# A change to a kernel

A Trainium2 kernel in raw Bass. Each change is traced through the code before it is run; then its result is given, and at the end why.

## The inputs

From the reference program:

~~~python
kernel_name = 'mk_gnn_preln_d2_gnn_r32_82bd08'
~~~

The reference program's inputs, by name, type and shape:

~~~text
x: float32 [50000, 128]
src: int32 [50000]
dst: int32 [50000]
edge_attr_64: float32 [50000, 64]
edge_weight: float32 [50000]
node_vec: float32 [50000]
L0_gnn_W0: float32 [128, 128]
L0_gnn_b0: float32 [128]
L0_gnn_W1: float32 [128, 128]
L0_gnn_b1: float32 [128]
L0_gnn_W2: float32 [128, 128]
L0_gnn_b2: float32 [128]
L0_gnn_g0: float32 [128]
L0_gnn_be0: float32 [128]
L0_gnn_g1: float32 [128]
L0_gnn_be1: float32 [128]
L1_gnn_Wt: float32 [1, 64]
L1_gnn_bt: float32 [64]
L1_gnn_Wq1: float32 [128, 128]
L1_gnn_bq1: float32 [128]
L1_gnn_Wk1: float32 [128, 128]
L1_gnn_bk1: float32 [128]
L1_gnn_Wv1: float32 [128, 128]
L1_gnn_bv1: float32 [128]
L1_gnn_We1: float32 [128, 128]
L1_gnn_Wskip1: float32 [128, 128]
L1_gnn_bskip1: float32 [128]
L1_gnn_Wq2: float32 [128, 128]
L1_gnn_bq2: float32 [128]
L1_gnn_Wk2: float32 [128, 128]
L1_gnn_bk2: float32 [128]
L1_gnn_Wv2: float32 [128, 128]
L1_gnn_bv2: float32 [128]
L1_gnn_We2: float32 [128, 128]
L1_gnn_Wskip2: float32 [128, 128]
L1_gnn_bskip2: float32 [128]
~~~

## The kernel

This version passes the check below. Parts that the changes do not touch are left out, as marked.

~~~python
import math
from contextlib import ExitStack
import concourse.bass as bass
from concourse import mybir
F32 = mybir.dt.float32
BF16 = mybir.dt.bfloat16
I32 = mybir.dt.int32
U32 = mybir.dt.uint32
ALU = mybir.AluOpType
ACT = mybir.ActivationFunctionType
AX = mybir.AxisListType
P = 128
NJ = 8
EG = 7
# ... lines 15 to 18 left out
W0COLS = 132
BIG = 1.0e38
ZPARTS = 14
# ... lines 22 to 25 left out
class Steps:
# ... lines 27 to 30 left out
    def mark(self, ins):
        ins.then_inc(self.sem, 1)
        self.k += 1
# ... lines 34 to 39 left out
def fresh_semaphores(nc, st, names, primed=None, gpsimd_dma=()):
    assert len(names) <= len(st.pool)
    nc.gpsimd.sem_clear(range(st.pool[0].num, st.pool[-1].num + 1))
    sems = dict(zip(names, st.pool))
    for name, credit in (primed or {}).items():
        nc.gpsimd.sem_inc(sems[name], credit)
    nc.all_engine_barrier()
    for name in gpsimd_dma:
        sems[name] = st.ctx.enter_context(nc.semaphore(f"{name}_{st.phase}"))
    return sems
def setup_phase(nc, st, a):
    N, E, EC, NR = st.N, st.E, st.EC, st.NR
    full = E // EC
    rest = E - full * EC
    s = fresh_semaphores(nc, st, ["fill", "load", "load2", "zero", "step", "diag", "bc", "diag2", "tri", "msgpad"])
    with ExitStack() as ctx:
        sb = lambda n, sh, d=F32: ctx.enter_context(nc.sbuf_tensor(n, sh, d))
        dst_i = sb("dst_i", [P, EC], I32)
        zeros = st.zeros
        next_i = sb("next_i", [P, 1], I32)
        nextf = sb("nextf", [P, 1])
        lastf = sb("lastf", [P, EC])
        tmp = sb("tmp", [P, EC])
# ... lines 63 to 66 left out
        block = ctx.enter_context(nc.Block())
        n_w = 0
        @block.gpsimd
        def _(pool):
            nc.gpsimd.memset(zeros[:, :], 0.0).then_inc(s["fill"], 1)
# ... lines 72 to 87 left out
        def _(sp):
            nonlocal n_w
            plain = [(st.w[0], a["L0_gnn_W0"]), (st.w[1], a["L0_gnn_W1"]), (st.w[2], a["L0_gnn_W2"])]
            for c in range(2):
                for j, name in enumerate(("Wk", "Wv", "Wq", "Wskip")):
                    plain.append((st.w4[:, c, j * P:(j + 1) * P], a[f"L1_gnn_{name}{c + 1}"]))
                    bias = a[f"L1_gnn_b{name[1:]}{c + 1}"]
                    plain.append((st.b4[:, c, j * P:(j + 1) * P],
                                  bias.rearrange("(o n) -> o n", o=1).broadcast_to([P, P])))
                plain.append((st.we[:, c * P:(c + 1) * P], a[f"L1_gnn_We{c + 1}"]))
            for layer in range(3):
                plain.append((st.b0[:, layer, :],
                              a[f"L0_gnn_b{layer}"].rearrange("(o n) -> o n", o=1).broadcast_to([P, P])))
            for j, name in enumerate(("g0", "be0", "g1", "be1")):
                plain.append((st.gb[:, j:j + 1], a[f"L0_gnn_{name}"].rearrange("(n o) -> n o", o=1)))
            TD = st.TD
            plain.append((st.wt[:, :], a["L1_gnn_Wt"].broadcast_to([P, TD])))
            plain.append((st.bt[:, :], a["L1_gnn_bt"].rearrange("(o n) -> o n", o=1).broadcast_to([P, TD])))
            for dst, src in plain:
                sp.dma_start(dst if isinstance(dst, bass.AP) else dst[:, :], src).then_inc(s["load"], 16)
            n_w = st.n_plain = len(plain)
            sp.wait_ge(s["fill"], 11)
            edge_lists = [(st.src_i, a["src"]), (dst_i, a["dst"]), (st.ew, a["edge_weight"])]
            for tile, flat in edge_lists:
                sp.dma_start(tile[0:full, :],
                             flat[0:full * EC].rearrange("(p t) -> p t", t=EC)).then_inc(s["load2"], 16)
                sp.dma_start(tile[full:full + 1, 0:rest],
                             flat[full * EC:E].rearrange("(o t) -> o t", o=1)).then_inc(s["load2"], 16)
            with nc.allow_non_contiguous_dma(reason="one element per partition"):
                sp.dma_start(next_i[0:full, :],
                             a["dst"][EC:EC + (full - 1) * EC + 1:EC].rearrange("(p o) -> p o", o=1)
                             ).then_inc(s["load2"], 16)
            G, tail = st.NGROUPS - 1, st.TAILP
            nvv = st.nv[:, :].rearrange("p (g j) -> p g j", j=NJ)
            sp.dma_start(nvv[:, 0:G, :],
                         a["node_vec"][0:G * P * NJ].rearrange("(g p j) -> p g j", p=P, j=NJ)
                         ).then_inc(s["load2"], 16)
            sp.dma_start(nvv[0:tail, G, :],
                         a["node_vec"][G * P * NJ:N].rearrange("(p j) -> p j", j=NJ)).then_inc(s["load2"], 16)
            sp.wait_ge(s["load"], 16 * n_w)
            sp.wait_ge(s["load2"], 16 * 9)
        @block.scalar
        def _(act):
            act.dma_start(st.msg[0:E, :].rearrange("(p r) d -> p (r d)", p=16),
                          a["edge_attr_64"].rearrange("(p r) d -> p (r d)", p=16),
                          max_dma_last_dim=32768).then_inc(st.filled, 16)
            act.wait_ge(s["fill"], 11)
# ... lines 135 to 148 stand in the diff
            chain.start(0)
            def link(ins):
                chain.mark(ins)
                chain.wait(dve)
            dve.wait_ge(s["load2"], 16 * 9)
            dve.wait_ge(s["load"], 16 * st.n_plain)
            link(nc.vector.tensor_copy(st.dstf[:, :], dst_i[:, :]))
            link(nc.vector.tensor_copy(nextf[:, :], next_i[:, :]))
            link(nc.vector.memset(st.cont[:, 0:1], 0.0))
            link(nc.vector.tensor_tensor(st.cont[:, 1:EC], st.dstf[:, 1:EC], st.dstf[:, 0:EC - 1], ALU.is_equal))
            link(nc.vector.memset(st.contn[:, EC - 1:EC], 0.0))
            link(nc.vector.tensor_scalar(st.contn[:, 0:EC - 1], st.cont[:, 1:EC], 1.0, None, ALU.mult))
            link(nc.vector.tensor_tensor(lastf[:, 0:EC - 1], st.dstf[:, 0:EC - 1], st.dstf[:, 1:EC], ALU.not_equal))
            link(nc.vector.tensor_tensor(lastf[:, EC - 1:EC], st.dstf[:, EC - 1:EC], nextf[:, :], ALU.not_equal))
            link(nc.vector.tensor_scalar(tmp[:, :], lastf[:, :], -float(NO_NODE), float(NO_NODE),
                                         ALU.mult, ALU.add))
            link(nc.vector.tensor_tensor(tmp[:, :], tmp[:, :], st.dstf[:, :], ALU.add))
            link(nc.vector.tensor_copy(st.sidx_i[:, :], tmp[:, :]))
            link(nc.vector.tensor_scalar(tmp[:, :], st.dstf[:, :], float(N - 1), None, ALU.min))
            link(nc.vector.tensor_copy(st.qidx_i[:, :], tmp[:, :]))
            link(nc.vector.tensor_scalar(st.pen[:, :], st.cont[:, :], BIG, -BIG, ALU.mult, ALU.add))
            link(nc.vector.tensor_scalar(st.penn[:, :], st.contn[:, :], BIG, -BIG, ALU.mult, ALU.add))
            first, last = st.dstf[:, 0:1], st.dstf[:, EC - 1:EC]
            link(nc.vector.tensor_scalar(st.in_first[:, :], st.dstf[:, :], first, None, ALU.is_equal))
            link(nc.vector.tensor_scalar(st.in_last[:, :], st.dstf[:, :], last, None, ALU.is_equal))
            link(nc.vector.tensor_tensor(ends[:, 0:1], first, last, ALU.not_equal))
            link(nc.vector.tensor_scalar(st.two_ended[:, :], ends[:, 0:1], 1.0, None, ALU.mult))
            link(nc.vector.tensor_tensor(ends[:, 1:2], ends[:, 0:1], lastf[:, EC - 1:EC], ALU.max))
            link(nc.vector.tensor_scalar(ends[:, 2:3], ends[:, 1:2], -float(NO_NODE), float(NO_NODE),
                                         ALU.mult, ALU.add))
            link(nc.vector.tensor_tensor(ends[:, 3:4], ends[:, 2:3], first, ALU.add))
            link(nc.vector.tensor_copy(st.carry_to[:, :], ends[:, 3:4]))
            link(nc.vector.tensor_copy(st.carry_from[:, :], first))
            dve.wait_ge(s["tri"], 2)
            link(nc.vector.tensor_scalar(diag[:, 0, :], st.ident[:, :], first, None, ALU.mult))
            chain.mark(nc.vector.tensor_scalar(diag[:, 1, :], st.ident[:, :], last, None, ALU.mult))
            dve.sem_inc(s["diag2"], 1)
            chain.wait(dve)
            nc.vector.memset(ends[:, 0:1], 0.0).then_inc(s["diag"], 1)
            dve.wait_ge(s["bc"], 1)
            for m, (row, col) in enumerate(((0, first), (1, first), (0, last), (1, last))):
                link(nc.vector.tensor_scalar(st.same[:, m, :], st.psA[:, 0, row * P:(row + 1) * P], col, None,
                                             ALU.is_equal))
            link(nc.vector.tensor_tensor(st.carry[:, :], st.same[:, 2, :], st.tri[:, :], ALU.mult))
            k3 = slice(0, 3)
            part = lambda m: bits[k3, m, :]
            b4 = st.b4[k3, :, :].rearrange("p c n -> p (c n)")
            link(nc.vector.tensor_copy(part(0), b4))
            link(nc.vector.tensor_tensor(left[k3, :], b4, part(0), ALU.subtract))
            link(nc.vector.tensor_copy(part(1), left[k3, :]))
            link(nc.vector.tensor_tensor(left[k3, :], left[k3, :], part(1), ALU.subtract))
            link(nc.vector.tensor_copy(part(2), left[k3, :]))
            b3 = st.bias3[k3, :, :].rearrange("p c n -> p (c n)")
            link(nc.vector.tensor_scalar(b3, part(0), st.ident[k3, 0:1], None, ALU.mult))
            for m in (1, 2):
                link(nc.vector.scalar_tensor_tensor(b3, part(m), st.ident[k3, m:m + 1], b3, ALU.mult, ALU.add))
            link(nc.vector.memset(st.ones3[:, :], 1.0))
            link(nc.vector.tensor_scalar(st.pen_same[:, :, :], st.same[:, :, :], BIG, -BIG, ALU.mult, ALU.add))
        @block.tensor
        def _(pe):
            pe.wait_ge(s["diag"], 1)
            nc.tensor.matmul(st.psA[:, 0, 0:P], st.ones[:, :], diag[:, 0, :], start=True, stop=True)
            nc.tensor.matmul(st.psA[:, 0, P:2 * P], st.ones[:, :], diag[:, 1, :],
                             start=True, stop=True).then_inc(s["bc"], 1)
def pipelined(eng, groups, stages, hi=None):
    deepest = max(lag for _, lag in stages)
    lo = -(-deepest // 2)
    hi = groups // 2 if hi is None else hi
    def step(k):
        for body, lag in stages:
            if 0 <= k - lag < groups:
                body(k - lag, (k - lag) % 2, (k - lag) // 2)
    for k in range(2 * lo):
        step(k)
    with eng.Fori(lo, hi) as pair:
        for c in range(2):
            for body, lag in stages:
                d = (c - lag) // 2
                body(2 * pair + (c - lag), (c - lag) % 2, pair + d if d else pair)
    for k in range(2 * hi, groups + deepest):
        step(k)
def node_phase(nc, st, kind, agg=None, add=None, resid=None, bias=None, w=None, wide=None, affine=None,
               stores=(), final=None, first_table=False):
# ... lines 232 to 249 stand in the diff
    ycols = W0COLS if kind == "deg" else P
    grouped = lambda t: t.rearrange("(g p j) d -> p g j d", p=P, j=NJ)
    with ExitStack() as ctx:
        sb = lambda n, sh, d=F32: ctx.enter_context(nc.sbuf_tensor(f"{n}_{st.phase}", sh, d))
        A = sb("A", [P, 2, NJ, acols]) if agg is not None else None
        Y = sb("Y", [P, 2, NJ, ycols]) if add is not None else None
        X = sb("X", [P, 2, NJ, P]) if resid is not None else None
        Z = sb("Z", [P, 2, NJ, P])
        S = sb("S", [P, 2, NJ, P]) if sage else Z
        nrm = sb("nrm", [P, 2, NJ, P]) if norm else Z
        bn = sb("bn", [P, 2, NJ, 6])
# ... lines 261 to 291 stand in the diff
                sp.wait_ge(s["z_out"], g + 1)
                if final.shape[0] == N and isinstance(g, int) and g == G:
                    sp.dma_start(final[G * P * NJ:N, :].rearrange("(p j) d -> p j d", j=NJ),
                                 Z[0:st.TAILP, slot, :, :]).then_inc(z_stored[slot], 16)
                else:
                    dst = grouped(final[0:G * P * NJ, :]) if final.shape[0] == N else grouped(final)
                    sp.dma_start(dst[:, bass.ds(g, 1), :, :].rearrange("p g j d -> p g (j d)"),
                                 Z[:, slot:slot + 1, :, :].rearrange("p g j d -> p g (j d)")
                                 ).then_inc(z_stored[slot], 16)
            def z_retire(g, slot, i):
                sp.wait_ge(z_stored[slot], 16 * (i + 1))
                sp.sem_inc(s["z_free"], 1)
# ... lines 304 to 311 stand in the diff
                    sp.wait_ge(s["y_out_odd"], (g + 1) * (units // 2) + 2)
                else:
                    sp.wait_ge(s["y_out"], (g + 1) * units + 4)
                if first_table:
                    sp.wait_ge(s["nv_put"], g + 1)
                for table, lo, hi in stores:
                    sp.dma_start(grouped(table)[:, bass.ds(g, 1), :, :].rearrange("p g j d -> p (g j) d"),
                                 O[:, slot, :, lo:hi]).then_inc(stored[slot], 16)
# ... lines 320 to 334 stand in the diff
                pool.wait_ge(loaded[slot], 16 * nload * (i + 1))
                if sage:
                    pool.wait_ge(s["taken"], g + 1)
                elif kind == "conv":
                    pool.wait_ge(s["tposed"], g * NJ + NJ)
                elif kind == "first":
                    pool.wait_ge(s["normed"], g * NJ + NJ)
                else:
                    pool.wait_ge(s["z_free"], g + 1)
                if kind == "first":
# ... lines 345 to 351 stand in the diff
                    pool.sem_inc(s["fence"], 1)
                    ins = nc.gpsimd.tensor_tensor(
                        S[:, slot, :, :], S[:, slot, :, :],
                        st.inv[:, bass.ds(g * NJ, NJ)].unsqueeze(2).broadcast_to([P, NJ, P]), ALU.mult)
                ins.then_inc(s["z_ready"], 1)
            pipelined(pool, G + 1, [(body, 0)])
        @block.vector
        def _(dve):
            if first_table:
                for slot in range(2):
                    nc.vector.memset(O[:, slot, :, P + 1:W0COLS], 1.0).then_inc(s["ones"], 1)
                dve.wait_ge(s["ones"], 2)
            chain = Steps(s["step"], (4 if kind == "deg" else 0)
                          + (2 * NJ - 1 if norm else 0))
            chain_b = Steps(s["step_b"], 1)
            bcast = lambda ap: ap.unsqueeze(2).broadcast_to([P, NJ, P])
# ... lines 368 to 378 stand in the diff
                    chain.mark(nc.vector.tensor_scalar(st.inv[:, bass.ds(g * NJ, NJ)], inv[:, slot, :], 1.0, None,
                                                       ALU.mult))
                    chain.wait(dve)
                if sage:
                    dve.wait_ge(s["normed"], g * NJ + NJ)
                    if final is not None:
                        dve.wait_ge(s["z_free"], g + 1)
                    shift = st.b0[:, bias, :].unsqueeze(1).broadcast_to([P, NJ, P])
                    if kind == "deg":
                        nc.vector.tensor_tensor(z, S[:, slot, :, :], bcast(st.inv[:, bass.ds(g * NJ, NJ)]),
                                                ALU.mult).then_inc(s["taken"], 1)
                        dve.wait_ge(s["taken"], g + 3)
                        chain.mark(nc.vector.tensor_tensor(z, z, shift, ALU.add))
                        chain.wait(dve)
                    else:
# ... lines 394 to 400 stand in the diff
                    for j in range(NJ):
                        chain.mark(nc.vector.bn_stats(bn[:, slot, j, :], Z[:, slot, j, :]))
                    chain.wait(dve)
                    dve.sem_inc(s["fence"], 1)
                    for j in range(NJ):
                        ins = nc.vector.bn_aggr(mv[:, slot, j, :], bn[:, slot, j, :])
                        if j < NJ - 1:
                            chain.mark(ins)
                    ins.then_inc(s["stats"], 1)
                    chain.wait(dve)
                chain.end()
            def normalise(g, slot, i):
                chain_b.start(g)
                dve.wait_ge(s["std"], g + 1)
                chain_b.mark(nc.vector.reciprocal(rstd[:, slot, :], std[:, slot, :]))
                chain_b.wait(dve)
                dve.wait_ge(s["tposed"], g * NJ + NJ)
                for j in range(NJ):
                    nc.vector.tensor_scalar(nrm[:, slot, j, :], Z[:, slot, j, :], mv[:, slot, j, 0:1],
                                            rstd[:, slot, j:j + 1], ALU.subtract,
                                            ALU.mult).then_inc(s["normed"], 1)
            def products_out(g, slot, i):
                dve.wait_ge(s["o_free"], g + 1)
                for u in range(0, units, 2):
                    dve.wait_ge(s["y_done"], g * units + u + 1 + 2 * units)
                    nc.vector.tensor_tensor(O[:, slot, u, :], psB[:, u % 4, :], st.b4[:, wide, :],
                                            ALU.add).then_inc(s["y_out"], 1)
            def node_vec_out(g, slot, i):
                dve.wait_ge(s["o_free"], g + 1)
                nc.vector.tensor_scalar(O[:, slot, :, P], st.nv[:, bass.ds(g * NJ, NJ)], 1.0, None,
                                        ALU.mult).then_inc(s["nv_put"], 1)
            stages = [(statistics, 0)] if norm or kind == "final" else []
            if norm:
                stages.insert(0 if kind == "first" else 1, (normalise, 1))
            if first_table:
                stages.append((node_vec_out, 2))
            if wide_n:
                stages.append((products_out, 2 if norm else 0))
            pipelined(dve, G + 1, stages)
        if kind == "final":
            return
        @block.scalar
        def _(act):
            def deviation(g, slot, i):
                act.wait_ge(s["stats"], g + 1)
                act.activation(std[:, slot, :], mv[:, slot, :, 1], ACT.Sqrt,
                               bias=st.eps[:, 0:1]).then_inc(s["std"], 1)
            def features(g, slot, i):
                for half in range(2):
                    act.wait_ge(s["tposed"], g * NJ + (half + 1) * HALF + 2 * NJ)
                    act.wait_ge(s["y_done"], g * units + units)
                    out = hT[:, slot, half * BANK:(half + 1) * BANK]
                    src = psA[:, 2 * slot + half, :]
                    if kind == "conv":
                        ins = act.activation(out, src, ACT.Copy)
                    elif affine is None:
                        ins = act.activation(out, src, ACT.Relu)
                    else:
                        ins = act.activation(out, src, ACT.Relu, scale=st.gb[:, affine:affine + 1],
                                             bias=st.gb[:, affine + 1:affine + 2])
                    ins.then_inc(s["h_ready"], 1)
            def products_out(g, slot, i):
                act.wait_ge(s["o_free"], g + 1)
                for u in range(units):
                    act.wait_ge(s["y_done"], g * units + u + 1 + 2 * units)
                    act.activation(O[:, slot, HALF * u:HALF * (u + 1), 0:P],
                                   psB[:, 2 * slot + u, :].rearrange("p (j d) -> p j d", d=P),
                                   ACT.Copy).then_inc(s["y_out"], 1)
            def odd_products_out(g, slot, i):
                act.wait_ge(s["o_free"], g + 1)
# ... lines 471 to 476 stand in the diff
        @block.tensor
        def _(pe):
            def transposes(g, slot, i):
                if norm:
                    pe.wait_ge(s["normed"], g * NJ + NJ + 2 * NJ)
                else:
                    pe.wait_ge(s["z_ready"], g + 3)
                pe.wait_ge(s["h_ready"], g * 2 + 2)
                for j in range(NJ):
                    nc.tensor.transpose(psA[:, 2 * slot + j // HALF, (j % HALF) * P:(j % HALF + 1) * P],
                                        nrm[:, slot, j, :], st.ident[:, :]).then_inc(s["tposed"], 1)
            def products(g, slot, i):
                for u in range(units):
                    if u % (units // 2) == 0:
                        pe.wait_ge(s["h_ready"], g * 2 + u // (units // 2) + 1 + 4)
                    if wide_n:
                        pe.wait_ge(s["y_out_odd" if u % 2 else "y_out"], g * (units // 2) + u // 2 + 1)
                    else:
                        pe.wait_ge(s["y_out"], g * units + u + 1)
                    if wide_n:
                        odd = u % 2 == 1
                        ins = nc.tensor.matmul(psB[:, u % 4, :], hT[:, slot, u * P:(u + 1) * P],
                                               st.w4[:, wide, :], start=True, stop=not odd)
                        if odd:
                            ins = nc.tensor.matmul(psB[:, u % 4, :], st.ones3[:, :], st.bias3[:, wide, :],
                                                   start=False, stop=True)
                    else:
                        for j in range(HALF):
                            t = u * HALF + j
                            ins = nc.tensor.matmul(psB[:, 2 * slot + u, j * P:(j + 1) * P],
                                                   hT[:, slot, t * P:(t + 1) * P], st.w[w][:, :],
                                                   start=True, stop=True)
                    ins.then_inc(s["y_done"], 1)
            pipelined(pe, G + 1, [(transposes, 0), (products, 1)])
def edge_groups(eng, total, body):
    with eng.Fori(0, total // 2) as i:
        for slot in range(2):
            body(2 * i + slot, slot, i)
def segment_sum_phase(nc, st, table, cols, agg, embed=False, take_rel=False, weighted=None):
    EC, NG = st.EC, st.EC // EG
    TD, MD = st.TD, st.MD
    names = ["idx_copied", "sidx_copied", "fence", "summed", "rel", "start",
             "msg0", "msg1", "step", "ang", "tenc", "tposed", "eat", "e_done", "e_out", "e_st0", "e_st1",
             "v0", "v1", "weighted", "tail",
             "sums_free", "eb_free"]
    primed = dict(summed=2 * EG, sums_free=2, rel=2, weighted=2, tenc=2, ang=2, tposed=2 * EG,
# ... lines 523 to 526 left out
    with ExitStack() as ctx:
        sb = lambda n, sh, d=F32: ctx.enter_context(nc.sbuf_tensor(f"{n}_{st.phase}", sh, d))
# ... lines 529 to 540 left out
        block = ctx.enter_context(nc.Block())
        @block.gpsimd
        def _(pool):
            def gathers(g, slot):
# ... lines 545 to 547 left out
                pool.sem_inc(s["fence"], 1)
# ... lines 549 to 551 left out
                pool.sem_inc(s["fence"], 1)
                for j in range(EG):
                    nc.gpsimd.indirect_dma_start(rows[:, slot, j, :], None, table[:, :],
                                                 bass.IndirectOffsetOnAxis(gidx[:, slot, j:j + 1], 0)
                                                 ).then_inc(rows_in[slot], 16)
            def retire(slot, i):
                pool.wait_ge(scat[slot], 16 * EG * (i + 1))
                pool.sem_inc(s["sums_free"], 1)
            def scatters(g, slot, midway=None):
# ... lines 561 to 564 left out
                pool.sem_inc(s["fence"], 1)
                for j in range(EG):
                    if j == 3 and midway is not None:
                        retire(*midway)
                    nc.gpsimd.indirect_dma_start(agg[:, :], bass.IndirectOffsetOnAxis(sidx[:, slot, j:j + 1], 0),
# ... lines 570 to 592 left out
        def _(dve):
            nc.vector.memset(sums[:, 1, EG - 1, :], 0.0).then_inc(s["start"], 1)
            dve.wait_ge(s["start"], 1)
            chain = Steps(s["step"], 6)
            def body(g, slot, i):
# ... lines 598 to 617 left out
                if embed:
# ... lines 619 to 621 left out
                    chain.mark(nc.vector.tensor_tensor(
# ... lines 623 to 625 left out
                    chain.mark(nc.vector.tensor_tensor(
                        a, a, st.bt[:, :].unsqueeze(1).broadcast_to([P, EG, TD]), ALU.add))
                    chain.wait(dve)
                    chain.mark(nc.vector.tensor_scalar(turn[:, :, :], a, 1.0 / (2 * math.pi), MAGIC,
                                                       ALU.mult, ALU.add))
                    chain.wait(dve)
                    chain.mark(nc.vector.tensor_scalar(turn[:, :, :], turn[:, :, :], MAGIC, None, ALU.subtract))
                    chain.wait(dve)
                    chain.mark(nc.vector.scalar_tensor_tensor(a, turn[:, :, :], -TWO_PI_HI, a, ALU.mult, ALU.add))
                    chain.wait(dve)
                    chain.mark(nc.vector.scalar_tensor_tensor(a, turn[:, :, :], -TWO_PI_LO, a, ALU.mult, ALU.add))
# ... lines 637 to 641 left out
            nc.vector.tensor_copy(st.tail[:, 0:cols], sums[:, 1, EG - 1, :]).then_inc(s["tail"], 1)
# ... lines 643 to 653 left out
        def _(sp):
            def load(g, slot):
                sp.dma_start(EA[:, slot, :, TD:TD + MD],
                             st.msg.rearrange("(p t) d -> p t d", p=P)[:, bass.ds(g * EG, EG), :]
                             ).then_inc(msg_in[slot], 16)
# ... lines 659 to 663 left out
            def load_next_then_store(g, slot):
                sp.wait_ge(s["tposed"], EG * g + EG + 2 * EG)
                load(g + 2, slot)
                store(g, slot)
            def retire(slot, i):
                sp.wait_ge(e_st[slot], 32 * (i + 1))
                sp.sem_inc(s["eb_free"], 1)
            load(0, 0)
            load(1, 1)
# ... lines 673 to 686 left out
        def _(act):
            def body(g, slot, i):
                act.wait_ge(s["ang"], g + 3)
                act.wait_ge(s["tposed"], EG * g + EG)
                act.activation(EA[:, slot, :, 0:TD], ang[:, slot, :, :], ACT.Sin, scale=-1.0,
                               bias=st.half_pi[:, 0:1]).then_inc(s["tenc"], 1)
                for half in range(2):
                    n = (4 if half == 0 else EG - 4) * P
                    act.wait_ge(s["tposed"], EG * g + (4 if half == 0 else EG) + 2 * EG)
# ... lines 696 to 707 left out
        def _(pe):
            def body(g, slot, i):
# ... lines 710 to 712 left out
                for j in range(EG):
                    nc.tensor.transpose(psA[:, 2 * slot + j // 4, (j % 4) * P:(j % 4 + 1) * P],
                                        EA[:, slot, j, :], st.ident[:, :]).then_inc(s["tposed"], 1)
                for b in range(4):
# ... lines 717 to 719 left out
                    for j in range(2 * b, min(2 * b + 2, EG)):
                        ins = nc.tensor.matmul(psB[:, b, (j % 2) * 2 * P:(j % 2 + 1) * 2 * P],
                                               eaT[:, slot, j * P:(j + 1) * P], st.we[:, :],
                                               start=True, stop=True)
                    ins.then_inc(s["e_done"], 1)
            edge_groups(pe, NG, body)
def carry_phase(nc, st, agg, cols):
    s = fresh_semaphores(nc, st, ["c", "sum"], gpsimd_dma=("got", "put"))
    with ExitStack() as ctx:
        row = ctx.enter_context(nc.sbuf_tensor(f"row_{st.phase}", [P, cols], F32))
        block = ctx.enter_context(nc.Block())
        @block.tensor
        def _(pe):
            nc.tensor.matmul(st.psA[:, 0, 0:cols], st.carry[:, :], st.tail[:, 0:cols],
                             start=True, stop=True).then_inc(s["c"], 1)
        @block.gpsimd
        def _(pool):
            nc.gpsimd.indirect_dma_start(row[:, :], None, agg[:, :],
# ... lines 738 to 740 left out
            nc.gpsimd.indirect_dma_start(agg[:, :], bass.IndirectOffsetOnAxis(st.carry_to[:, 0:1], 0),
# ... lines 742 to 749 left out
def score_phase(nc, st, conv):
    EC, NG = st.EC, st.EC // EG
    names = ["idx_copied", "fence", "scored", "v_ready", "step", "e0", "e1", "v_st0", "v_st1", "v_free"]
# ... lines 753 to 756 left out
    with ExitStack() as ctx:
        sb = lambda n, sh, d=F32: ctx.enter_context(nc.sbuf_tensor(f"{n}_{st.phase}", sh, d))
# ... lines 759 to 764 left out
        block = ctx.enter_context(nc.Block())
        @block.gpsimd
        def _(pool):
            def body(g, slot, i):
                pool.wait_ge(s["scored"], g + 1)
                pool.sem_inc(s["fence"], 1)
# ... lines 771 to 774 left out
                pool.sem_inc(s["fence"], 1)
# ... lines 776 to 784 left out
        def _(sp):
            def load(g, slot):
                sp.dma_start(Eb[:, slot, :, :], st.e[conv][:, bass.ds(g * EG, EG), :]).then_inc(e_in[slot], 16)
# ... lines 788 to 790 left out
            def store_then_load(g, slot):
                store(g, slot)
                sp.wait_ge(s["scored"], g + 3)
                load(g + 2, slot)
            def retire(slot, i):
                sp.wait_ge(v_st[slot], 16 * (i + 1))
                sp.sem_inc(s["v_free"], 1)
            load(0, 0)
            load(1, 1)
# ... lines 800 to 813 left out
        def _(dve):
            chain = Steps(s["step"], 3)
            def body(g, slot, i):
# ... lines 817 to 823 left out
                chain.mark(nc.vector.tensor_tensor(k, k, Eb[:, slot, :, :], ALU.add))
                chain.wait(dve)
                chain.mark(nc.vector.tensor_tensor(Q[:, slot, :, :], k, Q[:, slot, :, :], ALU.mult))
                chain.wait(dve)
                chain.mark(nc.vector.tensor_reduce(
                    dots[:, slot, :], Q[:, slot, :, :].rearrange("p t (h c) -> p (t h) c", h=HEADS),
                    AX.X, ALU.add))
# ... lines 831 to 836 left out
def softmax_phase(nc, st):
    EC = st.EC
    s = fresh_semaphores(nc, st, ["step", "d", "m", "e", "x", "t", "u"])
    H = HEADS
    with ExitStack() as ctx:
        sb = lambda n, sh, d=F32: ctx.enter_context(nc.sbuf_tensor(f"{n}_{st.phase}", sh, d))
        fwd = sb("fwd", [P, H, EC])
        seg = sb("seg", [P, H, EC])
# ... lines 845 to 849 left out
        pen_in = sb("pen_in", [P, 2, EC])
        out_of = sb("out_of", [P, 2, EC])
        block = ctx.enter_context(nc.Block())
        inside = (st.in_first, st.in_last)
        @block.vector
        def _(dve):
            chain = Steps(s["step"], 999)
            chain.start(0)
            def link(ins):
                chain.mark(ins)
# ... lines 860 to 865 left out
            for h in range(H):
# ... lines 867 to 871 left out
                link(nc.vector.tensor_scalar(diag[:, H + h, :], st.ident[:, :], seg[:, h, EC - 1:EC], None,
# ... lines 873 to 876 left out
            for side in range(2):
# ... lines 878 to 882 left out
                link(nc.vector.tensor_reduce(both[:, side, :], cand[:, side, :, :], AX.X, ALU.max))
# ... lines 884 to 902 left out
            link(nc.vector.tensor_scalar(part[:, H:2 * H], seg[:, :, EC - 1], st.two_ended[:, 0:1], None,
# ... lines 904 to 921 left out
        def _(pe):
            pe.wait_ge(s["d"], 1)
            for side in range(2):
                for h in range(H):
                    ins = nc.tensor.matmul(st.psA[:, side, h * P:(h + 1) * P], st.ones[:, :],
                                           diag[:, side * H + h, :], start=True, stop=True)
            ins.then_inc(s["m"], 1)
            pe.wait_ge(s["t"], 1)
            for side in range(2):
                for other in range(2):
                    mask = st.same[:, 2 * other + side, :]
                    ins = nc.tensor.matmul(st.psB[:, 0, side * H:(side + 1) * H], mask,
                                           part[:, other * H:(other + 1) * H],
                                           start=(other == 0), stop=(other == 1))
            ins.then_inc(s["u"], 1)
def build(nc, a, out):
    st = State()
    st.N, D = a["x"].shape
    st.E = a["src"].shape[0]
    st.MD = a["edge_attr_64"].shape[1]
    st.TD = a["L1_gnn_Wt"].shape[1]
    assert D == P and st.TD + st.MD == P
    st.NGROUPS = -(-st.N // (P * NJ))
    st.NR = st.NGROUPS * P * NJ
    st.TAILP = (st.N - (st.NGROUPS - 1) * P * NJ) // NJ
    st.EC = -(-st.E // (P * 2 * EG)) * 2 * EG
    assert st.TAILP * NJ == st.N - (st.NGROUPS - 1) * P * NJ and st.NGROUPS % 2 == 1
    assert st.E // st.EC == P - 1 and st.NR < NO_NODE and st.NR == P * st.EC
    EC, NR, N = st.EC, st.NR, st.N
    dram = lambda n, sh: nc.dram_tensor(n, sh, F32, kind="Internal").ap()
    st.msg = dram("msg_padded", [P * EC, st.MD])
    table0 = dram("table0", [NR, W0COLS])
    table1, table2 = dram("table1", [NR, P]), dram("table2", [NR, P])
    st.agg0, st.agg = dram("agg0", [NR, W0COLS]), dram("agg", [NR, P])
    x1 = dram("x1", [NR, P])
    st.kv, st.q, st.skip = dram("kv", [NR, 2 * P]), dram("q", [NR, P]), dram("skip", [NR, P])
    skip2 = dram("skip2", [NR, P])
    st.e = [dram(f"edge_emb{c}", [P, EC, P]) for c in range(2)]
    st.vj = dram("vj", [P, EC, P])
    with ExitStack() as ctx:
        sb = lambda n, sh, d=F32: ctx.enter_context(nc.sbuf_tensor(n, sh, d))
        st.src_i, st.sidx_i, st.qidx_i = sb("src_i", [P, EC], I32), sb("sidx_i", [P, EC], I32), sb("qidx_i", [P, EC], I32)
        st.dstf, st.ew, st.rel = sb("dstf", [P, EC]), sb("ew", [P, EC]), sb("rel", [P, EC])
        st.cont, st.contn, st.pen, st.penn = (sb(n, [P, EC]) for n in ("cont", "contn", "pen", "penn"))
        st.in_first, st.in_last = sb("in_first", [P, EC]), sb("in_last", [P, EC])
        st.nv, st.inv = sb("nv", [P, NR // P]), sb("inv_deg", [P, NR // P])
        st.alpha = sb("alpha", [P, HEADS, EC])
        st.ident, st.tri, st.ones = sb("ident", [P, P]), sb("tri", [P, P]), sb("ones", [P, P])
        st.carry = sb("carry", [P, P])
        st.same, st.pen_same = sb("same", [P, 4, P]), sb("pen_same", [P, 4, P])
        st.tail = sb("tail", [P, W0COLS])
        st.two_ended = sb("two_ended", [P, 1])
        st.carry_to, st.carry_from = sb("carry_to", [P, 1], I32), sb("carry_from", [P, 1], I32)
        st.eps, st.half_pi = sb("eps", [P, 1]), sb("half_pi", [P, 1])
        st.w = [sb(f"w{i}", [P, P]) for i in range(3)]
        st.w4, st.b4 = sb("w4", [P, 2, 4 * P]), sb("b4", [P, 2, 4 * P])
        st.bias3, st.ones3 = sb("bias3", [3, 2, 4 * P], BF16), sb("ones3", [3, P], BF16)
        st.we = sb("we", [P, 2 * P])
        st.b0 = sb("b0", [P, 3, P])
        st.gb = sb("gb", [P, 4])
# ... lines 982 to 988 stand in the diff
        def run(fn, *args, **kw):
            fn(nc, st, *args, **kw)
            nc.all_engine_barrier()
            st.phase += 1
        run(setup_phase, a)
        run(node_phase, "first", resid=a["x"], w=0, stores=[(table0, 0, W0COLS)], first_table=True)
        run(segment_sum_phase, table0, W0COLS, st.agg0, take_rel=True)
        run(carry_phase, st.agg0, W0COLS)
        run(node_phase, "deg", agg=st.agg0, add=table0, bias=0, w=1, affine=0, stores=[(table1, 0, P)])
        run(segment_sum_phase, table1, P, st.agg, embed=True)
        run(carry_phase, st.agg, P)
        run(node_phase, "sage", agg=st.agg, add=table1, bias=1, w=2, affine=2, stores=[(table2, 0, P)])
        run(segment_sum_phase, table2, P, st.agg)
        run(carry_phase, st.agg, P)
        tables = lambda skip: [(st.kv, 0, 2 * P), (st.q, 2 * P, 3 * P), (skip, 3 * P, 4 * P)]
        run(node_phase, "sage", agg=st.agg, add=table2, resid=a["x"], bias=2, wide=0, stores=tables(st.skip),
            final=x1)
        for conv in range(2):
            run(score_phase, conv)
            run(softmax_phase)
            run(segment_sum_phase, None, P, st.agg, weighted=True)
            run(carry_phase, st.agg, P)
            if conv == 0:
                run(node_phase, "conv", agg=st.agg, add=st.skip, wide=1, stores=tables(skip2))
        run(node_phase, "final", agg=st.agg, add=skip2, resid=x1, final=out)
_INS = ["x", "src", "dst", "edge_attr_64", "edge_weight", "node_vec",
        "L0_gnn_W0", "L0_gnn_b0", "L0_gnn_W1", "L0_gnn_b1", "L0_gnn_W2", "L0_gnn_b2",
        "L0_gnn_g0", "L0_gnn_be0", "L0_gnn_g1", "L0_gnn_be1", "L1_gnn_Wt", "L1_gnn_bt",
        "L1_gnn_Wq1", "L1_gnn_bq1", "L1_gnn_Wk1", "L1_gnn_bk1", "L1_gnn_Wv1", "L1_gnn_bv1", "L1_gnn_We1",
        "L1_gnn_Wskip1", "L1_gnn_bskip1", "L1_gnn_Wq2", "L1_gnn_bq2", "L1_gnn_Wk2", "L1_gnn_bk2",
        "L1_gnn_Wv2", "L1_gnn_bv2", "L1_gnn_We2", "L1_gnn_Wskip2", "L1_gnn_bskip2"]
def kernel(**inputs):
    import numpy as _np
    import concourse.bacc as _bacc
    from concourse import mybir as _mybir
    from concourse.bass_utils import run_bass_kernel_spmd as _run
    nc = _bacc.Bacc("TRN2", target_bir_lowering=False, num_devices=1)
    arrays, args = {}, {}
    for name in _INS:
        arr = _np.ascontiguousarray(inputs[name])
        arrays[f"in_{name}"] = arr
        args[name] = nc.dram_tensor(f"in_{name}", arr.shape, _mybir.dt.from_np(arr.dtype), kind="ExternalInput").ap()
    out = nc.dram_tensor("out_0", inputs["x"].shape, F32, kind="ExternalOutput").ap()
    build(nc, args, out)
    r = _run(nc, [arrays], core_ids=[0])
    return r.results[0]["out_0"]
~~~

## The check

Each version is built for the chip and then run in the instruction-level simulator with its race detector on. The run must end, and the outputs must be finite and agree with the reference within bounds. A version can fail by a data race, a semaphore race, a deadlock, NaN or inf, wrong values, a read of memory that it has not written, or a refusal by the build. The simulator fills memory that was never written with NaN and refuses most reads of bytes that still belong to an earlier tile.

## Change 1, to the kernel above

~~~diff
--- before.py
+++ after.py
@@ -135,14 +135,6 @@
             pad = (P * EC - E) * st.MD // 16
             act.dma_start(st.msg[E:P * EC, :].rearrange("(p r) d -> p (r d)", p=16),
                           zeros[0:16, 0:pad]).then_inc(st.filled, 16)
-            n = 0
-            for table, width in ((st.agg0, W0COLS), (st.agg, P)):
-                view = table.rearrange("(p r) d -> p (r d)", p=P)
-                piece = EC * width // ZPARTS
-                for k in range(ZPARTS):
-                    act.dma_start(view[:, k * piece:(k + 1) * piece], zeros[:, 0:piece]).then_inc(st.filled, 16)
-                    n += 1
-            st.fills = n + 2
         @block.vector
         def _(dve):
             chain = Steps(s["step"], 99)
@@ -232,18 +224,19 @@
     N, NR, G = st.N, st.NR, st.NGROUPS - 1
     norm = kind in ("first", "deg", "sage")
     sage = kind in ("deg", "sage")
-    nload = (agg is not None) + (add is not None) + (resid is not None)
+    first = kind == "first"
+    nload = 1 if first else 2
     wide_n = wide is not None
     units = NJ if wide_n else NJ // HALF
     ocols = BANK if wide_n else (W0COLS if first_table else P)
-    names = ["loaded0", "loaded1", "z_ready", "step", "stats", "std", "normed", "tposed", "h_ready", "y_done",
+    names = ["loaded0", "loaded1", "resid0", "resid1", "deg_in", "z_ready", "step", "stats", "std", "normed", "tposed", "h_ready", "y_done",
              "y_out", "nv_put", "stored0", "stored1", "z_out", "z_stored0", "z_stored1", "ones",
              "fence", "o_free", "z_free", "taken", "step_b", "y_out_odd", "z_sum"]
     nst = len(stores)
     primed = dict(z_ready=2, normed=2 * NJ, tposed=2 * NJ, h_ready=4, y_done=2 * units,
                   y_out=2 if wide_n else 4, y_out_odd=2, o_free=2, z_free=2, taken=2)
     s = fresh_semaphores(nc, st, names, primed)
-    loaded = (s["loaded0"], s["loaded1"])
+    loaded, resid_in = (s["loaded0"], s["loaded1"]), (s["resid0"], s["resid1"])
     stored = (s["stored0"], s["stored1"])
     z_stored = (s["z_stored0"], s["z_stored1"])
     acols = W0COLS if kind == "deg" else P
@@ -261,31 +254,23 @@
         mv = sb("mv", [P, 2, NJ, 2])
         std = sb("std", [P, 2, NJ])
         rstd = sb("rstd", [P, 2, NJ])
-        deg1 = sb("deg1", [P, 2, NJ])
+        deg, deg1 = sb("deg", [P, 2, NJ]), sb("deg1", [P, 2, NJ])
         inv = sb("inv", [P, 2, NJ])
         hT = sb("hT", [P, 2, NJ * P]) if kind != "final" else None
         O = sb("O", [P, 2, NJ, ocols]) if kind != "final" else None
         psA, psB = st.psA, st.psB
         block = ctx.enter_context(nc.Block())
-        def load(sp, g, slot, tail):
-            for tile, table in ((A, agg), (Y, add), (X, resid)):
-                if tile is None:
-                    continue
+        summands = [(X, resid)] if first else [(A, agg), (Y, add)]
+        def load(sp, g, slot, tail, tensors, sems):
+            for tile, table in tensors:
                 if table.shape[0] == N and tail:
                     src = table[G * P * NJ:N, :].rearrange("(p j) d -> p j d", j=NJ)
-                    sp.dma_start(tile[0:st.TAILP, slot, :, :], src).then_inc(loaded[slot], 16)
+                    sp.dma_start(tile[0:st.TAILP, slot, :, :], src).then_inc(sems[slot], 16)
                 else:
                     src = grouped(table[0:G * P * NJ, :]) if table.shape[0] == N else grouped(table)
                     sp.dma_start(tile[:, slot:slot + 1, :, :].rearrange("p g j d -> p g (j d)"),
                                  src[:, bass.ds(g, 1), :, :].rearrange("p g j d -> p g (j d)")
-                                 ).then_inc(loaded[slot], 16)
-        def consumed(sp, g):
-            if final is not None:
-                sp.wait_ge(s["z_out"], g + 1)
-            elif sage:
-                sp.wait_ge(s["taken"], g + 3)
-            else:
-                sp.wait_ge(s["z_ready"], g + 3)
+                                 ).then_inc(sems[slot], 16)
         @block.sync
         def _(sp):
             def z_out(g, slot, i):
@@ -304,8 +289,18 @@
             def load_next(g, slot, i):
                 if isinstance(g, int) and g + 2 > G:
                     return
-                consumed(sp, g)
-                load(sp, g + 2, slot, isinstance(g, int) and g + 2 == G)
+                if sage:
+                    sp.wait_ge(s["z_sum"], g + 1)
+                    if kind == "deg":
+                        sp.wait_ge(s["deg_in"], g + 1)
+                else:
+                    sp.wait_ge(s["z_ready"], g + 3)
+                load(sp, g + 2, slot, isinstance(g, int) and g + 2 == G, summands, loaded)
+            def load_next_resid(g, slot, i):
+                if isinstance(g, int) and g + 2 > G:
+                    return
+                sp.wait_ge(s["z_out"], g + 1)
+                load(sp, g + 2, slot, isinstance(g, int) and g + 2 == G, [(X, resid)], resid_in)
             def y_out(g, slot, i):
                 if wide_n:
                     sp.wait_ge(s["y_out"], (g + 1) * (units // 2) + 2)
@@ -320,15 +315,20 @@
             def y_retire(g, slot, i):
                 sp.wait_ge(stored[slot], 16 * nst * (i + 1))
                 sp.sem_inc(s["o_free"], 1)
-            load(sp, 0, 0, False)
-            load(sp, 1, 1, False)
-            stages = [(z_out, 0), (z_retire, 1)] if final is not None else []
-            stages.append((load_next, 0))
+            for g in range(2):
+                load(sp, g, g, False, summands, loaded)
+                if final is not None:
+                    load(sp, g, g, False, [(X, resid)], resid_in)
+            stages = [(load_next, 0)]
+            if final is not None:
+                stages += [(z_out, 1), (load_next_resid, 1), (z_retire, 2)]
+            if kind == "final":
+                stages = [(z_out, 0), (z_retire, 1), (load_next, 0), (load_next_resid, 0)]
             if nst:
-                stages += [(y_out, 2), (y_retire, 3)]
+                stages += [(y_out, 3), (y_retire, 4)]
             pipelined(sp, G + 1, stages, hi=(G - 2) // 2)
             if first_table:
-                sp.wait_ge(st.filled, 16 * st.fills)
+                sp.wait_ge(st.filled, 16 * (2 * ZPARTS + 2))
         @block.gpsimd
         def _(pool):
             def body(g, slot, i):
@@ -345,7 +345,13 @@
                     pool.sem_inc(s["fence"], 1)
                     ins = nc.gpsimd.tensor_copy(Z[:, slot, :, :], X[:, slot, :, :])
                 else:
+                    if kind == "deg":
+                        pool.sem_inc(s["fence"], 1)
+                        nc.gpsimd.tensor_copy(deg[:, slot, :], A[:, slot, :, P + 1]).then_inc(s["deg_in"], 1)
                     ins = nc.gpsimd.tensor_tensor(S[:, slot, :, :], A[:, slot, :, 0:P], Y[:, slot, :, 0:P], ALU.add)
+                if kind == "deg":
+                    ins.then_inc(s["z_sum"], 1)
+                    return
                 if kind == "sage":
                     ins.then_inc(s["z_sum"], 1)
                     pool.wait_ge(s["z_sum"], g + 1)
@@ -368,11 +374,13 @@
             def statistics(g, slot, i):
                 chain.start(g)
                 z = Z[:, slot, :, :]
-                dve.wait_ge(s["z_ready"], g + 3)
-                if kind in ("deg", "final"):
-                    dve.wait_ge(loaded[slot], 16 * nload * (i + 1))
                 if kind == "deg":
-                    chain.mark(nc.vector.tensor_scalar(deg1[:, slot, :], A[:, slot, :, P + 1], 1.0, None, ALU.add))
+                    dve.wait_ge(s["z_sum"], g + 1)
+                    dve.wait_ge(s["deg_in"], g + 1)
+                else:
+                    dve.wait_ge(s["z_ready"], g + 3)
+                if kind == "deg":
+                    chain.mark(nc.vector.tensor_scalar(deg1[:, slot, :], deg[:, slot, :], 1.0, None, ALU.add))
                     chain.wait(dve)
                     chain.mark(nc.vector.reciprocal(inv[:, slot, :], deg1[:, slot, :]))
                     chain.wait(dve)
@@ -394,7 +402,7 @@
                         nc.vector.tensor_tensor(z, S[:, slot, :, :], shift, ALU.add).then_inc(s["taken"], 1)
                         dve.wait_ge(s["taken"], g + 3)
                 if resid is not None and kind != "first":
-                    dve.wait_ge(loaded[slot], 16 * nload * (i + 1))
+                    dve.wait_ge(resid_in[slot], 16 * (i + 1))
                     nc.vector.tensor_tensor(z, z, X[:, slot, :, :], ALU.add).then_inc(s["z_out"], 1)
                     dve.wait_ge(s["z_out"], g + 1)
                 if norm:
@@ -471,6 +479,13 @@
                 for u in range(1, units, 2):
                     act.wait_ge(s["y_done"], g * units + u + 1 + 2 * units)
                     act.activation(O[:, slot, u, :], psB[:, u % 4, :], ACT.Copy).then_inc(s["y_out_odd"], 1)
+            if first_table:
+                for table, width in ((st.agg0, W0COLS), (st.agg, P)):
+                    view = table.rearrange("(p r) d -> p (r d)", p=P)
+                    piece = st.EC * width // ZPARTS
+                    for k in range(ZPARTS):
+                        act.dma_start(view[:, k * piece:(k + 1) * piece], st.zeros[:, 0:piece]
+                                      ).then_inc(st.filled, 16)
             stages = [(deviation, 0), (features, 1)] if norm else [(features, 0)]
             stages.append((odd_products_out, 2 if norm else 1) if wide_n else (products_out, 2))
             pipelined(act, G + 1, stages)
@@ -982,7 +997,7 @@
         st.wt, st.bt = sb("wt", [P, st.TD]), sb("bt", [P, st.TD])
         st.psA = ctx.enter_context(nc.psum_tensor("psA", [P, 4, BANK], F32))
         st.psB = ctx.enter_context(nc.psum_tensor("psB", [P, 4, BANK], F32))
-        st.pool = [ctx.enter_context(nc.semaphore(f"phase_sem{i}")) for i in range(30)]
+        st.pool = [ctx.enter_context(nc.semaphore(f"phase_sem{i}")) for i in range(34)]
         st.phase, st.ctx = 0, ctx
         st.zeros = sb("zeros", [P, EC * W0COLS // ZPARTS])
         st.filled = ctx.enter_context(nc.semaphore("filled"))
~~~

### Trace

**Step 1, the hunks.**
- Setup: the 28 zero-fill DMAs to `st.agg0` and `st.agg`, and `st.fills`, go away.
- `node_phase` head: `first`, `nload` of 1 or 2, new semaphores `resid0`, `resid1`, `deg_in`, tuple `resid_in`.
- Buffers: new `deg` tile [P,2,NJ]. `load` takes tensors and semaphores, and `consumed` goes.
- SP: `load_next` has new waits, `load_next_resid` is added, lags are changed, and the final wait is a constant.
- Pool: `deg` copies the degree column and signals `z_sum` and `deg_in`, not `z_ready`.
- DVE: `deg` waits `z_sum` and `deg_in` and reads `deg`; the residual waits `resid_in`.
- ACT: zero fills are issued when `first_table`.
- Pool of phase semaphores: 30 to 34.

**Step 2, zero fills.** Who writes `agg0` and `agg` before they are scattered into? ACT in the "first" phase issues 2*14 DMAs from `st.zeros`. That tile is filled by the `memset` of setup, for which ACT waited with `act.wait_ge(s["fill"], 11)`, and a barrier follows setup. `st.zeros` is [P, EC*132/14]; the pieces are EC*132/14 and EC*128/14, so both fit. `st.filled` is a separate semaphore, outside the cleared pool. It gets 16 from the msg load, 16 from the pad and 28*16 from the fills, 480 in all. SP waits `16 * (2 * ZPARTS + 2)` = 480, the full total, so no subset can satisfy it. The barrier of `run` then precedes the scatters. The "first" phase touches neither table otherwise. Whether an omitted line uses `st.fills` is not visible; the printed use is replaced.

**Step 3, names and semaphores.** The list had 25 names and now has 28, under 34. Does four more exceed the 256 on the core, of which some are reserved? The printed per-phase extras are two per carry phase; the other lists are left out, but 4 more is small. `deg` adds 64 bytes per partition, negligible.

**Step 4, load counts.** "first" loads X only, through `summands`, and pool waits 16*1*(i+1). Every other kind loads A and Y on `loaded[slot]`, 32 per trip, matching `nload = 2`. X goes to `resid_in[slot]`, 16 per trip, matched by `dve.wait_ge(resid_in[slot], 16 * (i + 1))`. Kinds with `resid` other than "first" are the wide "sage" and "final"; both have `final` set, so both get the X loads. "conv" has neither.

**Step 5, overwrite of A and Y in "deg".** The readers are pool's `tensor_copy(deg..., A[..., P + 1])` and the `tensor_tensor`. SP waits `z_sum >= g+1` and `deg_in >= g+1`, each a completion increment of its own reader. DVE no longer reads A. In "sage", `z_sum` is attached to the only reader. In "conv" and "final", `z_ready >= g+3` with 2 primed means add g completed. These close.

**Step 6, reuse of `deg` and S.** Pool g waits `taken >= g+1`; with 2 primed that is `taken` of g-2. DVE's `deg1` read of g-2 is followed by `chain.wait(dve)` before the instruction that increments `taken`, and that instruction itself reads S. So g=2 writes slot 0 only after both reads of g=0. The DVE read of `deg` comes after `deg_in >= g+1`, and S after `z_sum >= g+1`. The two pool instructions neither read each other's output nor share an output, so the warning about the Q7 cores in the Trainium skill's GPSIMD Engine Reference does not bite. The copy is fp32 SBUF to SBUF, legal there.

**Step 7, does anyone in "deg" still wait on `z_ready`?** `load_next` takes the sage branch, `transposes` takes `normed` because `norm` is true, and `statistics` takes the new branch. None remains.

**Step 8, overwrite of X.** `load_next_resid(g)` waits `z_out >= g+1`, incremented by the instruction that reads X of g. The Z tile is protected as before through `z_free`: `statistics(g)` needs `z_retire(g-2)`, and in "final" pool needs it.

**Step 9, loop limits.** G is even. `NR == P*EC` gives EC = 8*NGROUPS and EC is a multiple of 14, so NGROUPS is an odd multiple of 7. As a sample take 49: G=48, `hi`=23. Deepest 4 gives `lo`=2: k 0..3 unrolled, 4..45 in the loop, 46..52 after. `load_next` in the loop loads at most 47; k=46 loads 48 as the tail, k=47 returns. `load_next_resid` with lag 1 loads up to 46 in the loop; k=46 gives 47, k=47 gives 48 as the tail. "final" has deepest 1; its tail `z_out` at k=48 has an integer g. With lag 4, k=4 gives g=0, never negative. NGROUPS=7 would give hi=2=lo.

**Step 10, can later retirement lock the wide "sage"?** SP step k: `load_next(k)`, `z_out(k-1)`, `load_next_resid(k-1)`, `z_retire(k-2)`, `y_out(k-3)`, `y_retire(k-4)`. DVE step k starts with `statistics(k)`, needing `z_retire(k-2)`. Ahead of that on SP stand pool add k (needs load k from SP step k-2 and `taken` of k-2) and statistics k-1. Its residual k was loaded at SP step k-1. DVE's `products_out(k-2)` needs `o_free >= k-1`, that is `y_retire(k-4)`, at SP step k. Before it SP needs `y_out(k-3)`, whose products come from DVE and ACT step k-1. ACT's odd half has the same lag. The order is acyclic.

**Step 11, "conv", where DVE's `products_out` has lag 0.** `products_out(g)` needs `y_retire(g-2)`, now SP step g+2. That step needs `load_next(g+2)`: pool g+2 waits `tposed >= 8g+24`, that is transposes of g. PE issues transposes(g) after products(g-2) and before products(g-1), and they need features(g-2). Neither needs output g. `y_out(g-1)` needs products(g-1), outputs of g-1 freed by `y_retire(g-3)` at SP step g+1, and ACT's odd half of g-1, which follows features(g) and so again only transposes(g). The load of g+2 was issued at SP step g. No cycle, with one group of slack left.

**Step 12, "first", "deg" and "final".** In "first", DVE's `node_vec_out(k-2)` and ACT's `products_out(k-2)` need `y_retire(k-4)`, SP step k, which asks for pool k (normalise k-2, DVE step k-1) and outputs k-3. "deg" and plain "sage" match it, with pool k asking for `taken` of k-2. In "final", pool g needs `z_retire(g-2)` at SP step g-1, behind only `z_out(g-1)`. All advance.

**Step 13, phase ends.** All loads are waited by pool or DVE, and the stores by both retire stages up to G, so no DMA increment can cross the next clear.

**Step 14, weighing.** No fault was found. The riskiest new access is the early reload of A in "deg" beside the degree copy, closed by `sp.wait_ge(s["deg_in"], g + 1)`. The riskiest schedule is conv's lag of 4, closed by transposes(g) preceding products(g-1) on PE. The forecast is a pass, with small doubt left for omitted lines.

Verdict before the run: it passes the check (chance of passing: 90 in 100).

### Result

The version passed the check.

## Why change 1 passed

A near version deadlocked:

~~~text
DeadlockException: Deadlock detected!
simulate(): machine quiescent with 6 timeline(s) still parked — deadlock:
  Core 0: PL waits for SP, SP waits for PL.
  The program has branches, so an instruction said to be still to come may never run.
  Core 0: PL is stuck at I-8185 (TensorTensor, kernel.py:349): phase_sem23 (Sem123) is 2 and must be >= 3. SP I-8121 (EventSemaphore, just before kernel.py:271) would add 1, but comes 8 instructions after I-8575, where SP is stuck; 6 more instructions would add to it.
[cut]
~~~

From that version to this one:

~~~diff
--- before.py
+++ after.py
@@ -323,4 +323,6 @@
             if final is not None:
                 stages += [(z_out, 1), (load_next_resid, 1), (z_retire, 2)]
+            if kind == "final":
+                stages = [(z_out, 0), (z_retire, 1), (load_next, 0), (load_next_resid, 0)]
             if nst:
                 stages += [(y_out, 3), (y_retire, 4)]
~~~

The weak point is phase `"final"`. There `S` is `Z`, so Pool's add of group 2 overwrites slot 0 and first needs `pool.wait_ge(s["z_free"], g + 1)`: 3, with 2 primed. The third credit is `z_retire(0)`.

In the near version `"final"` kept the stages `load_next` 0, `z_out` 1, `load_next_resid` 1, `z_retire` 2. SP step 2 then begins with `load_next(2)`, which waits `z_ready` >= 5: 2 primed plus the adds of groups 0, 1 and 2. `z_retire(0)` stands later in that same step, so SP waits for Pool's third add and Pool for SP's credit. The message matches: counting `names` from 0, `phase_sem23` is `z_free`, "is 2 and must be >= 3". That I-8575 is the `z_ready` wait of `load_next(2)` is likely; the printed part does not name its semaphore.

The added override puts `(z_out, 0), (z_retire, 1)` before `(load_next, 0)`. The credit of group 0 now comes in SP step 1, after only `z_out(0)`, `load_next(0)`, `load_next_resid(0)` and `z_out(1)`, which need nothing past group 1. The wide `"sage"` phase can keep the late order: its Pool add writes a separate `S` under `taken`, and `load_next` waits `z_sum`. The rule comes from the code: a credit must not stand behind a wait in its own queue that needs it.

On a chip. No chip run of this version is shown, and a pass in the simulator leaves that open.

The trace in hindsight. The forecast was right. Step 12 decided it: "pool g needs `z_retire(g-2)` at SP step g-1, behind only `z_out(g-1)`", with step 8 noting that in "final" Pool itself needs that credit. Step 14 ranked the `A` reload and conv's lag of 4 as riskiest and did not name the "final" override, where the near version broke. The pass settles the doubts over the larger semaphore pool and any unseen use of `st.fills`. Step 3's other lists of per-phase extras rested on left-out lines. Step 9's 49 groups was a sample.

To carry over. When queue stages that hand back credits are moved later or behind loads, check for each phase kind whether the load's wait needs work that itself waits for that credit, above all where two tiles are one buffer, as `S` and `Z` are in "final".
